# A change to a kernel

A Trainium2 kernel in Tile for eight cores. Each change is traced through the code before it is run; then its result is given, and at the end why.

## The inputs

From the reference program:

~~~python
kernel_name = 'mk_seq_preln_d1_jaxref_r4_95ad8f'
~~~

The reference program's inputs, by name, type and shape, before any split over the cores:

~~~text
L0_attn_hidden_states: bfloat16 [1, 2048, 512]
L0_attn_Wq: bfloat16 [512, 512]
L0_attn_Wk: bfloat16 [512, 512]
L0_attn_Wv: bfloat16 [512, 512]
L0_attn_Wb: bfloat16 [512, 8]
L0_attn_conv_q: bfloat16 [512, 4]
L0_attn_conv_k: bfloat16 [512, 4]
L0_attn_conv_v: bfloat16 [512, 4]
L0_attn_norm_w: bfloat16 [64]
L0_attn_Wo: bfloat16 [512, 512]
L0_ffn_gate_w: bfloat16 [16, 512]
L0_ffn_expert_up_w: bfloat16 [16, 704, 512]
L0_ffn_expert_down_w: bfloat16 [16, 512, 352]
L0_ffn_shared_up_w: bfloat16 [1408, 512]
L0_ffn_shared_down_w: bfloat16 [512, 704]
~~~

## The kernel

This version passes the check below. Parts that the changes do not touch are left out, as marked.

~~~python
from concourse import mybir
import concourse.bass as bass
from concourse.libnrt import PhysicalAddress, get_dma_mask_from_physical, logical_to_physical_core_id
AF = mybir.ActivationFunctionType
OP = mybir.AluOpType
AX = mybir.AxisListType
BF = mybir.dt.bfloat16
F32 = mybir.dt.float32
I32 = mybir.dt.int32
G8 = [list(range(8))]
ALL = ("core_a", "core_b", "hbm")
CAP = 96
KB = CAP // 16
ROUNDS = (256 + CAP - 1) // CAP
def input_shard_spec():
    return {
        "L0_attn_hidden_states": (None, ALL, None),
        "L0_attn_conv_q": (ALL, None),
        "L0_attn_conv_k": (ALL, None),
        "L0_attn_conv_v": (ALL, None),
        "L0_ffn_expert_up_w": (ALL, None, None),
        "L0_ffn_expert_down_w": (ALL, None, None),
        "L0_ffn_shared_down_w": (None, ALL),
    }
def kernel(tc, ins, outs):
# ... lines 26 to 32 left out
    with cp as cp, tc.sbuf_pool(name="keep", bufs=1) as kp, tc.psum_pool(name="psum", bufs=1) as pp:
        BANKS = {"a": 4, "b": 3, "w": 1}
        turn = [0]
        tags = ["abababaw"]
        def ps(shape, dt=F32, tag=None):
            if tag is None:
                tag = tags[0][turn[0] % len(tags[0])]
                turn[0] += 1
            return pp.tile(shape, dt, name="ps", tag=tag, bufs=BANKS[tag])
        flip = [0]
        def evac(out, in_):
            flip[0] ^= 1
            if flip[0]:
                return nc.scalar.copy(out, in_)
            return nc.vector.tensor_copy(out, in_)
        def after(inst, *earlier):
            for e in earlier:
                tc.add_manual_dep(inst.ins, e.ins.name, nosync, reason="issue order")
            return inst
        def warm(n, rhs, *earlier):
            if n:
                pd = ps([128, 512], F32, "w")
            for _ in range(n):
                after(
                    nc.tensor.matmul(pd[:, 0 : rhs.shape[-1]], onesb[:], rhs, start=True, stop=True), *earlier
                )
        def exchange(pairs, stream):
            outs_ = [o for o, _, _ in pairs]
            with tc.collective(replica_groups=G8, shared_outs=outs_, sems=len(pairs), stream=stream) as cc:
                for sem, (o, i, pat) in zip(cc.sems, pairs):
                    kind = "rearrange" if "S" in pat.split("->")[0] else "repeat"
                    sizes = {"w": 16} if "w" in pat else None
                    n = cc.remote_dma_broadcast_einops(o, i, remote_sem=sem, sizes=sizes, **{kind: pat})
                    sent = next(
                        k for k in reversed(nc.cur_bb.bb.instructions) if k.engine == mybir.EngineType.Pool
                    )
                    cc.wait_inc(sem, n, acquire=[o])
            return sent
        onesb = cp.tile([128, 128], BF, name="onesb")
        nc.gpsimd.memset(onesb[:], 1.0)
        ident = cp.tile([128, 128], BF, name="ident")
# ... lines 74 to 76 left out
        zer = cp.tile([128, 512], BF, name="zer")
        nc.vector.memset(zer[:], 0.0)
        nc.scalar.preload_act_table_set("natural_log_exp_and_others")
        eps5 = cp.tile([128, 1], F32, name="eps5")
        nc.gpsimd.memset(eps5[:], 1e-5)
        epso = cp.tile([128, 1], F32, name="epso")
        nc.gpsimd.memset(epso[:], 0.04096e-6)
        mlow = cp.tile([128, 128], BF, name="mlow")
# ... lines 85 to 88 left out
        mup = cp.tile([128, 128], BF, name="mup")
# ... lines 90 to 92 left out
        mupx = cp.tile([128, 128], BF, name="mupx")
# ... lines 94 to 96 left out
        mlow64 = cp.tile([128, 64], BF, name="mlow64")
        id64 = cp.tile([128, 64], BF, name="id64")
# ... lines 99 to 102 left out
        bones = cp.tile([128, 128], BF, name="bones")
# ... lines 104 to 106 left out
        iota = cp.tile([128, CAP], F32, name="iota")
        nc.gpsimd.iota(iota[:], pattern=[[1, CAP]], base=1, channel_multiplier=0, allow_small_or_imprecise_dtypes=True)
        iotab = cp.tile([128, CAP], BF, name="iotab")
        nc.gpsimd.tensor_copy(iotab[:], iota[:])
        def newton_rsqrt(pool, y, v, shape):
            ti = pool.tile(shape, I32, name="nwt_i")
            t = pool.tile(shape, F32, name="nwt_t")
            nc.vector.tensor_scalar(ti[:], v.bitcast(I32), 1, None, OP.arith_shift_right)
            nc.vector.tensor_scalar(y.bitcast(I32), ti[:], -1, 0x5F3759DF, OP.mult, OP.add)
            for _ in range(3):
                nc.vector.scalar_tensor_tensor(t[:], y, -0.5, y, OP.mult, OP.mult)
                nc.vector.tensor_tensor(t[:], t[:], v, OP.mult)
                nc.vector.scalar_tensor_tensor(y, t[:], 1.5, y, OP.add, OP.mult)
        def exp_rsqrt(pool, y, v, shape, add, nm, scale=1.0):
            t = pool.tile(shape, F32, name="lnt" + nm)
            nc.scalar.activation(t[:], v, AF.Ln, bias=add, scale=scale)
            return nc.scalar.activation(y, t[:], AF.Exp, scale=-0.5)
        def layernorm(pool, dst, src, nm):
            st = pool.tile([128, 2, 6], F32, name="st" + nm)
            mv = pool.tile([128, 2, 2], F32, name="mv" + nm)
            rs = pool.tile([128, 2, 2], F32, name="rs" + nm)
            for t in range(2):
                nc.vector.bn_stats(st[:, t, :], src[:, t, :])
                nc.vector.bn_aggr(mv[:, t, :], st[:, t, :])
            exp_rsqrt(pool, rs[:, :, 0], mv[:, :, 1], [128, 2], eps5[:], nm)
            nc.vector.scalar_tensor_tensor(rs[:, :, 1], mv[:, :, 0], -1.0, rs[:, :, 0], OP.mult, OP.mult)
            for t in range(2):
                i = nc.vector.tensor_scalar(dst[:, t, :], src[:, t, :], rs[:, t, 0:1], rs[:, t, 1:2], OP.mult, OP.add)
            return i
        def transpose_x(dst, src):
            for k2 in range(2):
                pt = ps([128, 2, 256], BF)
                for k in range(2):
                    for t in range(2):
                        kc = k2 * 2 + k
                        nc.tensor.transpose(
                            pt[:, k, t * 128 : t * 128 + 128], src[:, t, kc * 128 : kc * 128 + 128], ident[:]
                        )
                i = evac(dst[:, k2 * 2 : k2 * 2 + 2, :], pt[:])
            return i
        pat = "R p S f -> S p R f"
        x_s = kp.tile([128, 2, 512], BF, name="x_s")
        wo = kp.tile([128, 8, 512], BF, name="wo")
        upT = kp.tile([128, 4, 2, 704], BF, name="upT")
        dnT = kp.tile([128, 2, 3, 512], BF, name="dnT")
        suT = kp.tile([128, 16, 4, 2, 6], BF, name="suT")
        nc.gpsimd.memset(suT[:], 0.0)
        sdT = kp.tile([96, 512], BF, name="sdT")
        nc.gpsimd.memset(sdT[:], 0.0)
        gT = kp.tile([128, 4, 16], BF, name="gT")
        suA = kp.tile([128, 8, 16, 4, 2, 6], BF, name="suA")
        sdA = kp.tile([128, 6, 512], BF, name="sdA")
        kv = kp.tile([128, 8, 256], BF, name="kv")
        q2 = kp.tile([128, 2064], BF, name="q2")
        nc.gpsimd.memset(q2[0:64, 0:1], 0.0)
        beta = kp.tile([128, 8, 2], F32, name="beta")
        nwf = kp.tile([128, 1], F32, name="nwf")
        dkv = kp.tile([128, 4, 128], BF, name="dkv")
        dq = kp.tile([128, 2, 64], BF, name="dq")
        o_s = kp.tile([128, 8, 128], BF, name="o_s")
        o_r = kp.tile([128, 8, 128], BF, name="o_r")
        rows = [(0, 128), (128, 128), (256, 96), (352, 128), (480, 128), (608, 96)]
        with tc.sbuf_pool(name="raw", bufs=1) as rp:
            nc.sync.dma_start(out=x_s[:], in_=x_d[0].rearrange("(t p) d -> p t d", p=128))
            wk = rp.tile([128, 4, 512], BF, name="wk")
            wv = rp.tile([128, 4, 512], BF, name="wv")
            wq = rp.tile([128, 4, 512], BF, name="wq")
            wb = rp.tile([128, 4, 8], BF, name="wb")
# ... lines 175 to 178 left out
            cvb = rp.tile([128, 2, 4], BF, name="cvb")
# ... lines 180 to 183 left out
            gw = rp.tile([16, 512], BF, name="gw")
            nc.sync.dma_start(out=gw[:], in_=ins["L0_ffn_gate_w"][:, :])
            nwb = rp.tile([128, 1], BF, name="nwb")
# ... lines 187 to 190 left out
            up_r = rp.tile([128, 2, 6, 512], BF, name="up_r")
            dn_r = rp.tile([128, 2, 4, 352], BF, name="dn_r")
            su_r = rp.tile([88, 2, 512], BF, name="su_r")
            sd_r = rp.tile([128, 4, 88], BF, name="sd_r")
            warm(13, zer[:])
            xn = rp.tile([128, 2, 512], BF, name="xn")
            i_ln = layernorm(rp, xn, x_s, "a")
            xnT = rp.tile([128, 4, 256], BF, name="xnT")
            i_xt = transpose_x(xnT, xn)
            wkv = rp.tile([128, 4, 8, 2, 64], BF, name="wkv")
            nc.vector.tensor_copy(wkv[:, :, :, 0, :], wk[:].rearrange("p k (h d) -> p k h d", d=64))
            after(nc.vector.tensor_copy(wkv[:, :, :, 1, :], wv[:].rearrange("p k (h d) -> p k h d", d=64)), i_ln)
            kv_s = rp.tile([128, 8, 256], BF, name="kv_s")
            q_s = rp.tile([64, 8, 256], BF, name="q_s")
            b_s = rp.tile([128, 8, 2], F32, name="b_s")
            for h2 in range(4):
# ... lines 207 to 227 left out
                bt = rp.tile([128, 8, 2], F32, name="bt")
# ... lines 229 to 245 left out
            def late(out, in_):
                i = nc.sync.dma_start(out=out, in_=in_)
                tc.add_manual_dep(i.ins, i_qe.ins.name, wait, reason="after the exchanges")
# ... lines 249 to 260 left out
            cvf = rp.tile([128, 4], F32, name="cvf")
            cqf = rp.tile([128, 2], F32, name="cqf")
# ... lines 263 to 272 left out
            with tc.sbuf_pool(name="delta", bufs=1, reuse_waits="tile") as dp:
                T = [dict() for _ in range(4)]
                for g in range(4):
                    T[g]["Bz"] = dp.tile([64, 3, 2, 64], F32, name=f"Bz{g}")
                    nc.gpsimd.memset(T[g]["Bz"][:, :, 0, :], 0.0)
                def sg(g):
                    return "ab"[g // 2]
                def tl(g, nm, shape, dt=BF, bufs=1):
                    T[g][nm] = t = dp.tile(shape, dt, name=f"{nm}{g}", bufs=bufs)
                    return t
                def st_kvc(g):
                    t0 = g * 512
                    dst = tl(g, "kvc", [128, 512])
                    pc = ps([128, 512], F32, sg(g))
                    for i in (3, 2, 1, 0):
                        s = 3 - i
                        lo = s if g == 0 else 0
                        nc.tensor.matmul(
                            pc[:, lo:512], dkv[:, i, :], kvf[:, t0 + lo - s : t0 + 512 - s], start=i == 3, stop=i == 0
                        )
                    nc.scalar.activation(dst[:], pc[:], AF.Silu)
                def st_qcp(g):
                    nc.gpsimd.tensor_copy(
                        q2[64:128, g * 512 : g * 512 + 512], q2[0:64, g * 512 + 1 : g * 512 + 513]
                    )
                def st_qc(g):
                    t0 = g * 512
                    dst = tl(g, "qc", [64, 512])
                    pc = ps([64, 512], F32, sg(g))
                    lo = 2 if g == 0 else 0
                    nc.tensor.matmul(pc[:], dq[:, 1, :], q2[:, t0 : t0 + 512], start=True, stop=False)
                    nc.tensor.matmul(pc[:, lo:], dq[:, 0, :], q2[:, t0 + lo - 2 : t0 + 510], start=False, stop=True)
                    T[g]["silu"] = nc.scalar.activation(dst[:], pc[:], AF.Silu)
                shr = {}
                def st_ksq(g):
                    kvc = T[g]["kvc"]
                    ksq = tl(g, "ksq", [64, 512])
                    nc.vector.tensor_tensor(ksq[:], kvc[0:64, :], kvc[0:64, :], OP.mult)
                    if g % 2 == 0:
                        shr["pss"] = ps([128, 8], F32, sg(g))
                    for j in range(4):
                        n = g % 2 * 4 + j
                        nc.tensor.matmul(
                            shr["pss"][:, n : n + 1], ksq[:, j * 128 : j * 128 + 128], onesb[0:64, 0:1], start=True, stop=True
                        )
                sc = dp.tile([128, 4, 16], F32, name="sc")
                def st_scal(g):
                    w = slice(g * 4, g * 4 + 8)
                    nc.vector.tensor_scalar(sc[:, 0, w], shr["pss"][:], 1e-6, None, OP.add)
                    nc.vector.reciprocal(sc[:, 1, w], sc[:, 0, w])
                    nc.vector.scalar_tensor_tensor(sc[:, 3, w], sc[:, 1, w], -1.0, bet[:, w], OP.mult, OP.mult)
                def st_scal2(g):
                    w = slice(g * 4, g * 4 + 8)
                    newton_rsqrt(dp, sc[:, 1, w], sc[:, 0, w], [128, 8])
                    nc.vector.tensor_tensor(sc[:, 2, w], sc[:, 1, w], bet[:, w], OP.mult)
                def dg(g, lo=0, hi=128):
                    return sc[lo:hi, 3, g * 4 : g * 4 + 4].unsqueeze(2).broadcast_to([hi - lo, 4, 64])
                def st_g(g):
                    kvc = T[g]["kvc"]
                    pg = T[g]["pg"] = ps([128, 2, 4, 64], F32, sg(g))
                    for j in range(4):
                        h0, h1 = (slice(j * 128 + h * 64, j * 128 + h * 64 + 64) for h in range(2))
                        nc.tensor.matmul(pg[0:64, 0, j, :], kvc[0:64, h0], kvc[0:64, h0], start=True, stop=True)
                        nc.tensor.matmul(pg[64:128, 0, j, :], kvc[0:64, h1], kvc[0:64, h1], start=True, stop=True)
                        nc.tensor.matmul(pg[64:128, 1, j, :], kvc[0:64, h1], kvc[0:64, h0], start=True, stop=True)
                def st_mt(g):
                    kvc, qc = T[g]["kvc"], T[g]["qc"]
                    pm = ps([128, 4, 128], F32, sg(g))
                    for j in range(4):
                        sl = slice(j * 128, j * 128 + 128)
                        nc.tensor.matmul(pm[:, j, :], kvc[0:64, sl], qc[:, sl], start=True, stop=True)
                    MT = tl(g, "MT", [128, 4, 128])
                    nc.vector.tensor_tensor(MT[:], pm[:], mup[:].unsqueeze(1).broadcast_to([128, 4, 128]), OP.mult)
                def st_n(g):
                    nmask = tl(g, "nmask", [128, 4, 64])
                    eng = nc.gpsimd if g % 2 else nc.vector
                    eng.tensor_tensor(nmask[:], mlow64[:].unsqueeze(1).broadcast_to([128, 4, 64]), dg(g), OP.mult)
                    P = tl(g, "P", [128, 4, 64])
                    N21 = tl(g, "N21", [128, 4, 64])
                    pg = T[g]["pg"]
                    nc.vector.tensor_tensor(P[:], pg[:, 0], nmask[:], OP.mult)
                    nc.vector.tensor_tensor(N21[64:128], pg[64:128, 1], dg(g, 64, 128), OP.mult)
                TTf = dp.tile([128, 16, 128], BF, name="TTf")
                eye = dp.tile([128, 4, 2, 64], BF, name="eye")
# ... lines 357 to 359 left out
                H = (slice(0, 64), slice(64, 128))
                def st_tr(g):
                    kvc = T[g]["kvc"]
                    pk = ps([128, 4, 128], BF, sg(g))
                    for j in range(4):
                        nc.tensor.transpose(pk[:, j, :], kvc[:, j * 128 : j * 128 + 128], ident[:])
                    kvt = tl(g, "kvt", [128, 4, 128])
                    nc.scalar.copy(kvt[:], pk[:])
                def st_rv(g):
                    kvt = T[g]["kvt"]
                    RV = tl(g, "RV", [128, 4, 128])
                    eb = sc[:, 2, g * 4 : g * 4 + 4].unsqueeze(2).broadcast_to([128, 4, 64])
                    nc.gpsimd.tensor_tensor(RV[:, :, 0:64], kvt[:, :, 64:128], eb, OP.mult)
                    nc.gpsimd.tensor_tensor(RV[:, :, 64:128], kvt[:, :, 0:64], dg(g), OP.mult)
                def st_qse(g):
                    qse = tl(g, "qse", [128, 2, 128])
                    qc4 = T[g]["qc"][:].rearrange("p (r b t) -> p r b t", r=2, b=2)
                    for b in range(2):
                        nc.gpsimd.tensor_tensor(
                            qse[b * 64 : b * 64 + 64, :, :], qc4[:, :, b, :], qc4[:, :, b, :], OP.mult
                        )
                def st_nt(g):
                    P = T[g]["P"]
                    PT = tl(g, "PT", [128, 4, 64])
                    TT = tl(g, "TT", [128, 4, 64], bufs=2)
                    pn = ps([128, 4, 64], BF, sg(g))
                    for j in range(4):
                        for h in H:
                            nc.tensor.transpose(pn[h, j, :], P[h, j, :], ident[h, h])
                    nc.scalar.copy(PT[:], pn[:])
                    nc.vector.tensor_tensor(TT[:], pn[:], id64[:].unsqueeze(1).broadcast_to([128, 4, 64]), OP.add)
                def st_sq(lv):
                    def f(g):
                        P, PT = T[g]["P"], T[g]["PT"]
                        n = 2 if lv < 5 else 1
                        PP = tl(g, "PP", [128, n, 4, 64], bufs=2)
# ... lines 396 to 406 left out
                def st_tt(lv):
                    def f(g):
                        P, TT = T[g]["P"], T[g]["TT"]
# ... lines 410 to 423 left out
                def st_x(g):
                    TT, N21 = TTf[:, g * 4 : g * 4 + 4, :], T[g]["N21"]
                    T11 = tl(g, "T11", [64, 4, 64])
                    X = tl(g, "X", [64, 4, 64])
                    pt = ps([64, 4, 64], BF, sg(g))
                    for j in range(4):
                        nc.tensor.transpose(pt[:, j, :], TT[0:64, j, 0:64], ident[0:64, 0:64])
                    px = ps([64, 4, 64], F32, sg(g))
                    for j in range(4):
                        nc.tensor.matmul(px[:, j, :], N21[64:128, j, :], TT[64:128, j, 64:128], start=True, stop=True)
                    nc.scalar.copy(T11[:], pt[:])
                    nc.vector.tensor_copy(X[:], px[:])
                def st_t21(g):
                    T11, X = T[g]["T11"], T[g]["X"]
                    px = ps([64, 4, 64], F32, sg(g))
                    for j in range(4):
                        nc.tensor.matmul(px[:, j, :], T11[:, j, :], X[:, j, :], start=True, stop=True)
                    nc.scalar.copy(TTf[0:64, g * 4 : g * 4 + 4, 64:128], px[:])
                def st_u(g):
                    RV = T[g]["RV"]
                    UW = tl(g, "UW", [128, 4, 128])
                    pu = ps([128, 4, 128], F32, sg(g))
                    for j in range(4):
                        nc.tensor.matmul(pu[:, j, :], TTf[:, g * 4 + j, :], RV[:, j, :], start=True, stop=True)
                    i = nc.scalar.copy(UW[:], pu[:])
                    if g == 1:
                        i = after(nc.scalar.preload_act_table_set("natural_log_exp_and_others"), i, T[3]["silu"])
                        T[g]["table"] = i
                def st_ab(g):
                    UW, kvt, MT, qc = T[g]["UW"], T[g]["kvt"], T[g]["MT"], T[g]["qc"]
                    pab = ps([64, 4, 2, 64], F32, sg(g))
                    i64 = ident[0:64, 0:64]
                    if g > 1:
                        nc.tensor.matmul(pab[:], ident[:, 0:64], eye[:], start=True, stop=False)
                    for j in range(4):
                        wd, k_ = UW[:, j, 64:128], kvt[:, j, 0:64]
                        if j:
                            nc.tensor.matmul(pab[:, j, 0, :], wd, k_, start=g < 2, stop=g < 2)
                        else:
                            nc.tensor.matmul(pab[:, j, 0, :], k_, wd, start=g < 2, stop=g < 2)
                        nc.tensor.matmul(pab[:, j, 1, :], k_, UW[:, j, 0:64], start=g < 2, stop=g < 2 or j == 3)
                    AT = tl(g, "AT", [64, 3, 64])
                    CC = tl(g, "CC", [64, 4, 2, 64])
                    if g < 2:
                        nc.vector.tensor_tensor(CC[:, 0, :, :], pab[:, 0, :, :], eye[0:64, 0, :, :], OP.add)
                        nc.vector.tensor_tensor(AT[:], pab[:, 1:, 0, :], eye[0:64, 1:, 0, :], OP.add)
                    else:
                        nc.vector.tensor_copy(AT[:], pab[:, 1:, 0, :])
                        nc.scalar.copy(CC[:, 0, :, :], pab[:, 0, :, :])
                    nc.scalar.copy(T[g]["Bz"][:, :, 1, :], pab[:, 1:, 1, :])
                    pqt = ps([64, 4, 128], F32, sg(g))
                    nc.tensor.matmul(pqt[:], i64, qc[:].rearrange("p (j t) -> p j t", j=4), start=True, stop=False)
                    for j in range(4):
                        nc.tensor.matmul(pqt[:, j, :], UW[:, j, 64:128], MT[:, j, :], start=False, stop=j == 3)
                    Qt = tl(g, "Qt", [64, 4, 128])
                    nc.scalar.copy(Qt[:], pqt[:])
                def st_comp(j):
                    def f(g):
                        if g == 3 and j == 3:
                            return
                        AT, CC, Bz = T[g]["AT"], T[g]["CC"], T[g]["Bz"]
                        h = 1 if g == 0 or j == 3 else 0
                        pc = ps([64, 2, 64], F32, sg(g))
                        i = nc.tensor.matmul(pc[:, h:, :], AT[:, j - 1, :], CC[:, j - 1, h:, :], start=True, stop=True)
                        if j < 3:
                            warm({1: 3, 3: 0}.get(g, 0), zer[:, 0:256], i)
                        nc.vector.tensor_tensor(CC[:, j, h:, :], pc[:, h:, :], Bz[:, j - 1, h:, :], OP.add)
                    return f
                def st_qh(g):
                    if g == 0:
                        return
                    CC, Qt = T[g]["CC"], T[g]["Qt"]
                    Qh = tl(g, "Qh", [64, 3, 128])
                    pq = ps([64, 3, 128], F32, sg(g))
                    for j in range(1, 4):
                        nc.tensor.matmul(pq[:, j - 1, :], CC[:, j - 1, 0, :], Qt[:, j, :], start=True, stop=True)
                    nc.scalar.copy(Qh[:], pq[:])
                def st_tra(g):
                    if g in (1, 2):
                        AcT = tl(g, "AcT", [64, 64])
                        pt = ps([64, 64], F32, sg(g))
                        nc.tensor.matmul(pt[:], T[g]["CC"][:, 2, 0, :], T[g]["AT"][:, 2, :], start=True, stop=True)
                        nc.scalar.copy(AcT[:], pt[:])
                def st_state(g):
                    if g == 0:
                        T[1]["S"] = T[0]["CC"][:, 3, 1, :]
                    elif g < 3:
                        S = dp.tile([64, 64], BF, name=f"S{g}")
                        pS = ps([64, 64], F32, sg(g))
                        i = nc.tensor.matmul(pS[:], T[g]["AcT"][:], T[g]["S"], start=True, stop=True)
                        warm({2: 0}.get(g, 0), zer[:, 0:256], i)
                        nc.vector.tensor_tensor(S[:], pS[:], T[g]["CC"][:, 3, 1, :], OP.add)
                        T[g + 1]["S"] = S[:]
                def st_o(g):
                    UW, MT, Qt, CC = T[g]["UW"], T[g]["MT"], T[g]["Qt"], T[g]["CC"]
                    po = T[g]["po"] = ps([128, 2, 128], F32, "aabb"[g])
                    outs_ = [po[(j % 2) * 64 : (j % 2) * 64 + 64, j // 2, :] for j in range(4)]
                    for j in range(4):
                        nc.tensor.matmul(outs_[j], UW[:, j, 0:64], MT[:, j, :], start=j < 2, stop=False)
                    pn2 = T[g]["pn2"] = ps([128, 2, 128], F32, "aaba"[g])
                    nc.tensor.matmul(pn2[:], bones[:], T[g]["qse"][:], start=True, stop=False)
                    for j in range(1, 4):
                        nc.tensor.matmul(
                            outs_[j], CC[:, j - 1, 1, :], Qt[:, j, :], start=False, stop=g == 0 and j > 1
                        )
                    i_o = None
                    if g:
                        for j in range(4):
                            q_ = T[g]["Qh"][:, j - 1, :] if j else Qt[:, 0, :]
                            i_o = nc.tensor.matmul(outs_[j], T[g]["S"], q_, start=False, stop=j > 1)
                    warm({3: 0}.get(g, 0), zer[:, 0:256], i_o)
                    osq = tl(g, "osq", [128, 2, 128])
                    nc.scalar.activation(osq[:], po[:], AF.Square, scale=float(0.04096**-0.5))
                def st_on(g):
                    pn2, osq, po = T[g]["pn2"], T[g]["osq"], T[g]["po"]
                    T[g]["norm"] = nc.tensor.matmul(pn2[:], bones[:], osq[:], start=False, stop=True)
                    osc = tl(g, "osc", [128, 2, 128], F32)
                    exp_rsqrt(dp, osc[:], pn2[:], [128, 2, 128], epso[:], f"o{g}", 0.04096)
                    nc.vector.scalar_tensor_tensor(
                        o_s[:, g * 2 : g * 2 + 2, :], po[:], nwf[:], osc[:], OP.mult, OP.mult
                    )
                def calls(a):
                    b = a + 1
                    c = []
                    def add(f, *gs):
                        c.extend((f, g) for g in gs)
                    add(st_kvc, a, b)
                    add(st_qcp, a, b)
                    add(st_ksq, a, b)
                    add(st_g, a, b)
                    add(st_scal, a)
                    add(st_qc, a)
                    add(st_n, a, b)
                    add(st_qc, b)
                    add(st_nt, a, b)
                    add(st_scal2, a)
                    fill = {1: (st_tr, a), 2: (st_tr, b), 3: (st_mt, a), 4: (st_mt, b)}
                    for lv in range(1, 6):
                        add(st_sq(lv), a, b)
                        add(st_tt(lv), a, b)
                        if lv in fill:
                            c.append(fill[lv])
                        if lv == 3:
                            add(st_rv, a, b)
                            add(st_qse, a, b)
                    add(st_x, a, b)
                    add(st_t21, a, b)
                    add(st_u, a, b)
                    add(st_ab, a, b)
                    add(st_comp(1), a, b)
                    add(st_comp(2), a, b)
                    add(st_tra, a, b)
                    add(st_comp(3), a, b)
                    add(st_state, a, b)
                    add(st_qh, a, b)
                    if a:
                        add(st_o, 0, 1)
                        add(st_on, 0, 1)
                        add(st_o, a, b)
                        add(st_on, a, b)
                    return c
                def tpin(*args):
                    return tc.keep_in_program_order(nc.tensor.transpose(*args))
                def t_su(i):
                    pt = ps([128, 4, 88], BF, "w")
                    for kc in range(4):
                        tpin(pt[:, kc, :], su_r[:, i, kc * 128 : kc * 128 + 128], ident[0:88, 0:88])
                    nc.vector.tensor_copy(
                        suT[:, :, :, i, 0:5].rearrange("p w c k -> p c k w"),
                        pt[:, :, 0:80].rearrange("p c (k w) -> p c k w", w=16),
                    )
                    nc.scalar.copy(suT[:, 0:8, :, i, 5].rearrange("p w c -> p c w"), pt[:, :, 80:88])
                def t_sd():
                    pt = ps([88, 512], BF, "w")
                    for j in range(4):
                        tpin(pt[:, j * 128 : j * 128 + 128], sd_r[:, j, :], ident[:])
                    evac(sdT[0:88, :], pt[:])
                    exchange(
                        [
                            (
                                suA[:].rearrange("p r w c g k -> p r (w c g k)"),
                                suT[:].rearrange("p w c g k -> p (w c g k)"),
                                "R p f -> S p R f",
                            ),
                            (sdA[:], sdT[:], "R (k w) f -> S (R w) k f"),
                        ],
                        "shared",
                    )
                def t_g():
                    pt = ps([128, 4, 16], BF, "w")
                    for kc in range(4):
                        tpin(pt[:, kc, :], gw[:, kc * 128 : kc * 128 + 128], ident[0:16, 0:16])
                    evac(gT[:], pt[:])
                def t_up(e, i):
                    r0, rn = rows[i]
                    pt = ps([128, 4, 128], BF, "w")
                    for kc in range(4):
                        tpin(
                            pt[:, kc, 0:rn], up_r[0:rn, e, i, kc * 128 : kc * 128 + 128], ident[0:rn, 0:rn]
                        )
                    evac(upT[:, :, e, r0 : r0 + rn], pt[:, :, 0:rn])
                def t_dn(e, c):
                    rn = rows[c][1]
                    pt = ps([128, 512], BF, "w")
                    for j in range(4):
                        tpin(
                            pt[0:rn, j * 128 : j * 128 + 128], dn_r[:, e, j, c * 128 : c * 128 + rn], ident[:]
                        )
                    evac(dnT[0:rn, e, c, :], pt[0:rn, :])
                ffn = [(t_up, e, i) for e in range(2) for i in range(6)]
                ffn += [(t_su, 0), (t_su, 1), (t_sd,), (t_g,)]
                ffn += [(t_dn, e, c) for e in range(2) for c in range(3)]
                OFFSET = 6
                FFN_FROM = 16
                c0, c1 = calls(0), calls(2)
                k = 0
                while c0 or c1:
                    if c0:
                        f, g = c0.pop(0)
                        f(g)
                    if k >= FFN_FROM and ffn:
                        f, *a = ffn.pop(0)
                        f(*a)
                    if k >= OFFSET and c1:
                        f, g = c1.pop(0)
                        f(g)
                    k += 1
                warm(7, zer[:], T[3]["norm"])
                exchange([(o_r[:], o_s[:], pat)], "attn")
        with tc.sbuf_pool(name="moe", bufs=1, reuse_waits="tile") as mp, tc.sbuf_pool(
            name="moew", bufs=3, reuse_waits="tile"
        ) as wp:
            x1 = mp.tile([128, 2, 512], F32, name="x1")
            xn2 = mp.tile([128, 2, 512], BF, name="xn2")
            pws = [ps([128, 512]) for _ in range(2)]
            for b in range(2):
                after(nc.tensor.matmul(pws[b][:], ident[:], x_s[:, b, :], start=True, stop=False), T[3]["norm"])
            for b in range(2):
                for h in range(8):
                    i_wo = nc.tensor.matmul(
                        pws[b][:],
                        o_r[b * 64 : b * 64 + 64, h, :],
                        wo[b * 64 : b * 64 + 64, h, :],
                        start=False,
                        stop=h == 7,
                    )
            warm(10, zer[:], i_wo)
            st2 = mp.tile([128, 2, 6], F32, name="st2")
            mv2 = mp.tile([128, 2, 2], F32, name="mv2")
            rs2 = mp.tile([128, 2, 2], F32, name="rs2")
            for b in range(2):
                nc.vector.bn_stats(st2[:, b, :], pws[b][:])
                nc.vector.bn_aggr(mv2[:, b, :], st2[:, b, :])
            exp_rsqrt(mp, rs2[:, :, 0], mv2[:, :, 1], [128, 2], eps5[:], "b")
            nc.vector.scalar_tensor_tensor(rs2[:, :, 1], mv2[:, :, 0], -1.0, rs2[:, :, 0], OP.mult, OP.mult)
            nc.scalar.activation(xn2[:, 0, :], pws[0][:], AF.Identity, bias=rs2[:, 0, 1:2], scale=rs2[:, 0, 0:1])
            nc.vector.tensor_scalar(xn2[:, 1, :], pws[1][:], rs2[:, 1, 0:1], rs2[:, 1, 1:2], OP.mult, OP.add)
            xn2T = mp.tile([128, 4, 256], BF, name="xn2T")
            i_xt = transpose_x(xn2T, xn2)
            for b in range(2):
                after(nc.scalar.copy(x1[:, b, :], pws[b][:]), i_xt)
            lg = ps([128, 2, 16])
            for t in range(2):
                for kc in range(4):
                    nc.tensor.matmul(
                        lg[:, t, :], xn2T[:, kc, t * 128 : t * 128 + 128], gT[:, kc, :], start=kc == 0, stop=kc == 3
                    )
            mx = mp.tile([128, 2], F32, name="mx")
            nc.vector.tensor_reduce(mx[:], lg[:], AX.X, OP.max)
            ex = mp.tile([128, 2, 16], F32, name="ex")
            nc.vector.tensor_tensor(ex[:], lg[:], mx[:].unsqueeze(2).broadcast_to([128, 2, 16]), OP.subtract)
            i_exp = nc.scalar.activation(ex[:], ex[:], AF.Exp)
            after(nc.scalar.preload_act_table_set("silu_and_others"), i_exp)
            gs = mp.tile([128, 2, 8], F32, name="gs")
            nc.gpsimd.memset(gs[:], -1.0)
            nc.vector.tensor_reduce(gs[:, :, 0:4], ex[:].rearrange("p t (g k) -> p t g k", g=4), AX.X, OP.max)
            m8 = mp.tile([128, 2, 8], F32, name="m8")
            for t in range(2):
                nc.vector.max(m8[:, t, :], gs[:, t, :])
            gm = mp.tile([128, 2, 4], F32, name="gm")
            nc.vector.tensor_tensor(gm[:], gs[:, :, 0:4], m8[:, :, 1:2].broadcast_to([128, 2, 4]), OP.is_ge)
            mk = mp.tile([128, 2, 16], F32, name="mk")
            nc.vector.tensor_tensor(
                mk[:].rearrange("p t (g k) -> p t g k", g=4),
                ex[:].rearrange("p t (g k) -> p t g k", g=4),
                gm[:].unsqueeze(3).broadcast_to([128, 2, 4, 4]),
                OP.mult,
            )
            m8b = mp.tile([128, 2, 8], F32, name="m8b")
            for t in range(2):
                nc.vector.max(m8b[:, t, :], mk[:, t, :])
            sel = mp.tile([128, 2, 16], F32, name="sel")
            nc.vector.tensor_tensor(sel[:], mk[:], m8b[:, :, 3:4].broadcast_to([128, 2, 16]), OP.is_ge)
            selb = mp.tile([128, 2, 16], BF, name="selb")
            nc.vector.tensor_copy(selb[:], sel[:])
            ppos = ps([128, 3, 16])
            nc.tensor.matmul(ppos[:, 0, :], mupx[:], selb[:, 0, :], start=True, stop=True)
            nc.tensor.matmul(ppos[:, 1, :], onesb[:], selb[:, 0, :], start=True, stop=False)
            nc.tensor.matmul(ppos[:, 1, :], mupx[:], selb[:, 1, :], start=False, stop=True)
            nc.tensor.matmul(ppos[:, 2, :], onesb[:], selb[:, 0, :], start=True, stop=False)
            nc.tensor.matmul(ppos[:, 2, :], onesb[:], selb[:, 1, :], start=False, stop=True)
            posm = mp.tile([128, 2, 16], F32, name="posm")
            nc.vector.scalar_tensor_tensor(posm[:], ppos[:, 0:2, :], 1.0, sel[:], OP.add, OP.mult)
            cw = mp.tile([128, 2, 16], F32, name="cw")
            ws = mp.tile([128, 2, 2], F32, name="ws")
            def gate_weights():
                nc.vector.tensor_tensor(cw[:], sel[:], mk[:], OP.mult)
                nc.vector.tensor_reduce(ws[:, :, 0], cw[:], AX.X, OP.add)
                nc.vector.tensor_reduce(ws[:, :, 1], ex[:], AX.X, OP.add)
                nc.vector.scalar_tensor_tensor(ws[:, :, 0], ws[:, :, 1], 1e-20, ws[:, :, 0], OP.mult, OP.add)
                nc.vector.reciprocal(ws[:, :, 1], ws[:, :, 0])
                nc.vector.tensor_tensor(cw[:], cw[:], ws[:, :, 1:2].broadcast_to([128, 2, 16]), OP.mult)
            cmax = mp.tile([128, 1], F32, name="cmax")
            cnt_s = mp.tile([1, 8], F32, name="cnt_s")
            cnt_r = mp.tile([1, 8, 8], F32, name="cnt_r")
            over_f = mp.tile([1, 1], F32, name="over_f")
            over = mp.tile([1, 1], I32, name="over")
            Sel = mp.tile([128, 2, 2, 8, CAP], BF, name="Sel")
            XS = [mp.tile([128, 8, 4 * CAP], BF, name=f"XS{i}") for i in range(2)]
            XR = [mp.tile([128, 8, 4, CAP], BF, name=f"XR{i}") for i in range(2)]
            Y = [mp.tile([128, KB, 512], BF, name=f"Y{i}") for i in range(2)]
            YR = [mp.tile([128, KB, 512], BF, name=f"YR{i}") for i in range(2)]
            SelW = mp.tile([128, 2, 2, KB, 8, 16], BF, name="SelW")
            SWT = mp.tile([128, 2, KB, 2, 128], BF, name="SWT")
            aS = mp.tile([128, 6, 256], BF, name="aS")
            def build_sel(dst, i, pos):
                for half in range(2):
                    for b in range(2):
                        i_sel = nc.vector.tensor_tensor(
                            dst[:, b, i, half * 4 : half * 4 + 4, :],
                            iotab[:].unsqueeze(1).broadcast_to([128, 4, CAP]),
                            pos[:, b, half * 8 + i : half * 8 + 8 : 2].unsqueeze(2).broadcast_to([128, 4, CAP]),
                            OP.is_equal,
                        )
                return i_sel
            def build_selw(dst, i, pos):
                for b in range(2):
                    for S in range(8):
                        e = 2 * S + i
                        nc.gpsimd.tensor_scalar(
                            dst[:, b, i, :, S, :],
                            iotab[:].rearrange("p (k w) -> p k w", w=16),
                            pos[:, b, e : e + 1],
                            cw[:, b, e : e + 1],
                            OP.is_equal,
                            OP.mult,
                        )
            def gather(i):
                xs4 = XS[i][:].rearrange("p s (k c) -> p s k c", k=4)
                for half in range(2):
                    for kc in range(4):
                        pgt = ps([128, 4, CAP])
                        for b in range(2):
                            nc.tensor.matmul(
                                pgt[:],
                                xn2[:, b, kc * 128 : kc * 128 + 128],
                                Sel[:, b, i, half * 4 : half * 4 + 4, :],
                                start=b == 0,
                                stop=b == 1,
                            )
                        if kc == 3 or (kc == 1 and half):
                            nc.vector.tensor_copy(xs4[:, half * 4 : half * 4 + 4, kc, :], pgt[:])
                        else:
                            nc.scalar.copy(xs4[:, half * 4 : half * 4 + 4, kc, :], pgt[:])
            def send_x(i, stream):
                exchange([(XR[i][:].rearrange("p r k c -> p r (k c)"), XS[i][:], pat)], stream)
            silus = []
            def expert(i, between=lambda: None):
                aT = wp.tile([128, 3, 8 * CAP], BF, name="aT", bufs=2)
                xr = XR[i][:].rearrange("p r c (k w) -> p c k r w", w=16)
                hb = KB // 2
                for half in range(2):
                    if half:
                        between()
                    for c in range(3):
                        r0, rn = rows[c]
                        pg = ps([128, hb, 8, 16])
                        pu = ps([128, hb, 8, 16])
                        for pq, off in ((pg, 0), (pu, 352)):
                            for kc in range(4):
                                nc.tensor.matmul(
                                    pq[0:rn],
                                    upT[:, kc, i, off + r0 : off + r0 + rn],
                                    xr[:, kc, half * hb : half * hb + hb, :, :],
                                    start=kc == 0,
                                    stop=kc == 3,
                                )
                        sg = wp.tile([128, hb * 128], BF, name="sg")
                        nc.scalar.activation(sg[0:rn], pg[0:rn].rearrange("p k r w -> p (k r w)"), AF.Silu)
                        nc.vector.tensor_tensor(
                            aT[0:rn, c, half * hb * 128 : (half + 1) * hb * 128],
                            pu[0:rn].rearrange("p k r w -> p (k r w)"),
                            sg[0:rn],
                            OP.mult,
                        )
                    for k in range(half * hb, half * hb + hb):
                        py = ps([128, 512])
                        for c in range(3):
                            rn = rows[c][1]
                            nc.tensor.matmul(
                                py[:], aT[0:rn, c, k * 128 : k * 128 + 128], dnT[0:rn, i, c, :], start=c == 0, stop=c == 2
                            )
                        evac(Y[i][:, k, :], py[:])
            def send_y(i, stream):
                exchange(
                    [
                        (
                            YR[i][:].rearrange("p k f -> p (k f)"),
                            Y[i][:].rearrange("p k f -> p (k f)"),
                            "R (S w) f -> S (R w) f",
                        )
                    ],
                    stream,
                )
            def build_swt(i):
                for k2 in range(0, KB, 2):
                    pt = ps([128, 2, 2, 128], BF)
                    for k in range(2):
                        for b in range(2):
                            nc.tensor.transpose(
                                pt[:, k, b, :], SelW[:, b, i, k2 + k, :, :].rearrange("p s w -> p (s w)"), ident[:]
                            )
                    evac(SWT[:, i, k2 : k2 + 2, :, :], pt[:])
            def shared_up(c0, c1):
                for c in range(c0, c1):
# ... lines 849 to 854 left out
                    sg = wp.tile([128, 256], BF, name="sgs")
                    a = nc.scalar.activation(sg[:], pg[:, 0, :], AF.Silu)
                    tc.add_manual_dep(a.ins, i_exp.ins.name, nosync, reason="one table switch")
                    if c < 4:
                        su = wp.tile([128, 256], BF, name="su")
# ... lines 860 to 885 left out
            PIECES = [(b, slice(c, c + 256)) for b in range(2) for c in (0, 256)]
            def add_shared(py, b, cols, start=False):
                return [
                    nc.tensor.matmul(
                        py[:], aS[:, c, b * 128 : b * 128 + 128], sdA[:, c, cols], start=start and c == 0, stop=False
                    )
                    for c in range(6)
                ]
            def add_expert(py, b, cols, i, start=False):
                return [
                    nc.tensor.matmul(
                        py[:],
                        SWT[:, i, k, b, :],
                        YR[i][:, k, cols],
                        start=start and k == 0,
                        stop=i == 1 and k == KB - 1,
                    )
                    for k in range(KB)
                ]
            y = mp.tile([128, 2, 512], BF, name="y")
            fin = mp.tile([128, 2, 8, 512], BF, name="fin")
# ... lines 907 to 945 left out
            if ROUNDS > 1:
                pos_r = mp.tile([128, 2, 16], F32, name="pos_r")
# ... lines 948 to 971 left out
~~~

## The check

Each version is built for the chip and then run in the instruction-level simulator with its race detector on. The run must end, and the outputs must be finite and agree with the reference within bounds. A version can fail by a data race, a semaphore race, a deadlock, NaN or inf, wrong values, a read of memory that it has not written, or a refusal by the build. The simulator fills memory that was never written with NaN and refuses most reads of bytes that still belong to an earlier tile. Tile gives a tile its slot at its first write; tiles of one tag take their slots in the order in which the code first writes them, while other ready work may be reordered; a deadlock over slots is found when the kernel is built.

## Change 1, to the kernel above

~~~diff
--- before.py
+++ after.py
@@ -633,7 +633,7 @@
                 ffn = [(t_up, e, i) for e in range(2) for i in range(6)]
                 ffn += [(t_su, 0), (t_su, 1), (t_sd,), (t_g,)]
                 ffn += [(t_dn, e, c) for e in range(2) for c in range(3)]
-                OFFSET = 6
+                OFFSET = 9
                 FFN_FROM = 16
                 c0, c1 = calls(0), calls(2)
                 k = 0
~~~

### Trace

1. One hunk: `OFFSET = 6` becomes 9. The loop now pops the first call of `c1` (groups 2 and 3) at k=9 instead of k=6. Tile shapes, bank counts, pools and semaphores keep their definitions. What moves is the trace order of groups 2/3 against groups 0/1 and against the `ffn` transposes.

2. The lists by hand. In `calls(0)`: kvc 0-1, qcp 2-3, ksq 4-5, g 6-7, scal 8, qc(a) 9, n 10-11, qc(b) 12, nt 13-14, scal2 15. The five levels with their fillers run 16-43, then x 44-45, t21 46-47, u 48-49, ab 50-51, comp1/comp2 52-55, tra 56-57, comp3 58-59, state 60-61, qh 62-63. `calls(2)` adds o(0), o(1), on(0), on(1), o(2), o(3), on(2), on(3) at 64-71. Entry j of `c0` runs at k=j, and entry j of `c1` at k=j+9. The last call is at k=80, and `while c0 or c1` still drains both lists.

3. Does `shr["pss"]` get overwritten before group 0 has read it? `st_ksq(2)` is at 4+9=13 and assigns a new tile. `st_scal(0)`, the last reader of the first one, is at k=8. `st_ksq(3)` at 14 and `st_scal(2)` at 17 use the new one. The gap was 10 against 8 before and is now wider.

4. Is each Python entry set before its use? `st_u(1)` at k=49 needs `T[3]["silu"]`. `st_qc(3)` sets it at 12+9=21. `st_state(2)` at 69 needs `T[2]["S"]`, which `st_state(1)` sets at 61 through `T[g + 1]["S"] = S[:]`. `st_o(1)` at 74 needs `T[1]["Qh"]`, set at 63, and `T[1]["S"]`, set at 60. `T[3]["norm"]` is set at 80, before the `warm(7, ...)` after the loop. No lookup comes too early.

5. Data across groups: `st_qc(2)` at k=18 reads `q2[:, t0 + lo - 2 : t0 + 510]`, so columns 1022-1533. Its shifted half, partitions 64-127, needs `st_qcp(1)` at k=3 and `st_qcp(2)` at k=11. Both precede it. `sc` columns are 0-7 for `st_scal(0)` and 8-15 for `st_scal(2)`, which are disjoint.

6. Could the PSUM slots deadlock? Within the printed stage functions, `sg(g)` gives "a" to groups 0/1 and "b" to groups 2/3. The crossing allocations are in `st_o`: `po` takes "aabb"[g] and `pn2` takes "aaba"[g]. The first, o(0), is at 64+9=73, after `c0` ends at k=63; with 6 it was at 70, also after. So the sequence of first writes of tag "a" is unchanged, and tag "b" follows `c1` alone.
At the peak, o(0) and o(1) hold four "a" banks, the full count, and on(0)/on(1) at 75-76 release them. Then o(2) takes two "b" banks, and o(3) one "b" and one "a": three "b" in all, which fits.

7. Tag "w" has one bank. `ffn` has 12+4+6=22 entries, at k=16-37. The warms of `st_comp` run only for g=1, at k=53 and 55; the zero counts never call `ps`. The final `warm(7)` is later. The order within "w" is the same.

8. `tpin` keeps program order on transposes. Could that close a cycle? Every producer of `pt` inputs (`late` loads) is traced before the loop, and each `pt` is evacuated in its own call. The bank's earlier holder therefore finishes earlier in program order. A pinned transpose may stall other TensorE work but waits on nothing traced after it.

9. Shared SBUF scratch: `nwt_i` and `nwt_t` are used by `st_scal2(0)` at 15 and `st_scal2(2)` at 24, in the same order as before. The other printed tiles carry g in their names. `evac` alternation in the printed code occurs only in `ffn` calls and `transpose_x`; both engines it picks can read PSUM, as the Trainium skill's PSUM page states.

10. Activation tables and exchange: the Silu calls of group 3 end at k=21, and the preload at 49 is held behind them by `after(..., i, T[3]["silu"])`. The "shared" exchange is traced at k=30 from `suT`/`sdT`. Pool calls around it (`st_n(3)` at 20, `st_rv(0)` at 31, `st_rv(2)` at 40) take no data from it, so no circular wait appears.

11. The bodies of `st_sq` and `st_tt` are partly left out; printed users touch per-g tiles and per-g slices of `TTf`. The riskiest point is the "a" bank handover to `st_o(0)`, closed by k=73 against the last `c0` call at k=63. The forecast is a pass with shifted timing only.

Verdict before the run: it passes the check (chance of passing: 91 in 100).

### Result

The version passed the check.

## Why change 1 passed

A near version read memory that it had not written, or went out of bounds:

~~~text
concourse.bass_interp.WorkerFailure: Worker process crashed during simulation: 1 (exit code 1), 2 (exit code 1), 3 (exit code 1), 4 (exit code 1), 5 (exit code 1), 6 (exit code 1), 7 (exit code 1), 8 (exit code 1)
Worker 1 raised RuntimeError: Attempt to read data for psum tensor ps_435 (id: 18) accessed memory that's potentially conflicting with
- ps_264 (line 41, id: 7)
(The other workers' errors are in this exception's `raised`, and on stderr.)
~~~

From that version to this one:

~~~diff
--- before.py
+++ after.py
@@ -634,5 +634,5 @@
                 ffn += [(t_su, 0), (t_su, 1), (t_sd,), (t_g,)]
                 ffn += [(t_dn, e, c) for e in range(2) for c in range(3)]
-                OFFSET = 3
+                OFFSET = 9
                 FFN_FROM = 16
                 c0, c1 = calls(0), calls(2)
~~~

The place most easily broken is the shared name `shr["pss"]`. `st_ksq(2)` rebinds it with `shr["pss"] = ps([128, 8], F32, sg(g))`, and `st_scal(0)` looks it up when traced and reads all eight columns through `shr["pss"][:]`.

`st_scal(0)` is entry 8 of `c0` and `st_ksq(2)` entry 4 of `c1`, guarded by `k >= OFFSET`. With `OFFSET = 9` the rebinding comes at k=13, five trips after the read at k=8; with 6 it came at k=10.

In the near version `OFFSET = 3` puts it at k=7. At k=8 `c0` goes first, so `st_scal(0)` gets group 2's new tile. `st_ksq(2)` wrote columns 0-3 only; columns 4-7 wait for `st_ksq(3)`, later in the same trip. The read therefore touches bytes that an earlier tile still owns, which is what the message says of `ps_435` and `ps_264`. It does not name the stage, but in the printed code this is the only read of a `ps` tile that `OFFSET = 3` moves ahead of the writes of its columns.

The deciding rule is the code's own: a Python lookup takes the latest binding, and Tile orders accesses to the tile it was given, whichever was meant. The simulator's refusal of such bytes only exposes it.

On a chip. No chip run of this version is shown, and a pass in the simulator leaves that open.

The trace in hindsight. Step 3 decided it: 13 and 14 against 8, correctly counted.

Step 8, "(`late` loads)": `gw`, which `t_g` reads, comes by a plain `nc.sync.dma_start`. The rest of that step leans on left-out load calls.

Step 9, "The other printed tiles carry g in their names": `sc`, `TTf` and `eye` do not. Its "only in `ffn` calls and `transpose_x`" is also wrong: `expert` and `build_swt` call `evac`.

Step 10, "is held behind them": `T[3]["silu"]` is the Silu of `st_qc(3)` alone, and the Silu of `st_kvc(3)` is not named in that `after`.

Step 11, "The riskiest point is the "a" bank handover": even with 3, `st_o(0)` falls at k=67, after 63. The place that breaks is `shr["pss"]`.

Steps 6, 9 and 11 rest partly on the left-out bodies of `st_sq` and `st_tt`; the pass settles that doubt for this simulator run.

To carry over. When a change shifts the interleaving of two traced call lists, check each shared Python name that one list rebinds (here `shr["pss"]`): the other list's last lookup must be traced before the rebinding, with same-trip order counted.
